# A change to a kernel

A Trainium2 kernel in raw Bass. Each change is traced through the code before it is run; then its result is given, and at the end why.

## The inputs

From the reference program:

~~~python
kernel_name = 'mk_vit_tower_d1_tok_img1024_r4_765c38'
~~~

The reference program's inputs, by name, type and shape:

~~~text
x: float32 [16, 3, 96, 96]
L0_tok_W: float32 [256, 768]
L0_tok_b: float32 [256]
L0_tok_class_token: float32 [1, 1, 256]
L0_tok_pos_embedding: float32 [1, 37, 256]
L0_attn_Wq: float32 [256, 1024]
L0_attn_bq: float32 [1024]
L0_attn_Wk: float32 [256, 1024]
L0_attn_bk: float32 [1024]
L0_attn_Wv: float32 [256, 1024]
L0_attn_bv: float32 [1024]
L0_attn_Wo: float32 [1024, 256]
L0_attn_bo: float32 [256]
L0_ffn_router_w: float32 [256, 8]
L0_ffn_router_b: float32 [8]
L0_ffn_w1: float32 [8, 256, 1024]
L0_ffn_b1: float32 [8, 1024]
L0_ffn_w2: float32 [8, 1024, 256]
L0_ffn_b2: float32 [8, 256]
~~~

## The kernel

This version passes the check below. Parts that the changes do not touch are left out, as marked.

~~~python
from contextlib import ExitStack
import concourse.bass as bass
from concourse import mybir
IMAGES, CHANNELS, SIDE, PATCH = 16, 3, 96, 16
GRID = SIDE // PATCH
SEQ = GRID * GRID + 1
TOKENS = IMAGES * SEQ
D = 256
DC = D // 128
PATCH_IN = CHANNELS * PATCH * PATCH
PC = PATCH_IN // 128
HEADS, HD = 16, 64
PAIRS = HEADS * HD // 128
EXPERTS, HIDDEN = 8, 1024
HC = HIDDEN // 128
CAP = -(-TOKENS * 5 // (EXPERTS * 4))
SLOTS = EXPERTS * CAP
HALF_SLOTS = SLOTS // 2
EMB_ROWS = SEQ + 2
TILES = [(s, min(128, TOKENS - s)) for s in range(0, TOKENS, 128)]
NT = len(TILES)
PER = 3
AT = [(s, min(PER * SEQ, TOKENS - s)) for s in range(0, TOKENS, PER * SEQ)]
W3 = PER * SEQ
HALF = TOKENS // 2
# ... lines 26 to 33 stand in the diff
    with ctx:
        def sem(name):
            return ctx.enter_context(nc.semaphore(name))
        arena = ctx.enter_context(nc.sbuf_tensor("arena", [128, 212736 // 4], f32))
        base = nc.sbuf_base - 212736
        at = [base]
# ... lines 40 to 44 left out
        def sb(name, shape, dt, offset=None):
            n_bytes = 2 if dt == bf16 else 4
            for n in shape[1:]:
                n_bytes *= n
            return nc.alloc_sbuf_tensor_at(name, shape, dt, offset=region(n_bytes) if offset is None else offset)
        EXPERT_BYTES = 4 * (DC * HIDDEN + HC * D)
# ... lines 51 to 54 left out
        r_qk = region(4 * 2 * PAIRS * TOKENS)
        r_e = region(4 * 4 * 8 * W3)
        r_lnT = region(4 * DC * TOKENS)
# ... lines 58 to 63 left out
        lnT_lo = sb("lnT_lo", [128, DC, TOKENS], f32r, r_own[0] + 2 * EXPERT_BYTES - 4 * DC * TOKENS)
        b2_sb = sb("b2_sb", [CAP, EXPERTS, D], f32, r_qkvw + EXPERT_BYTES)
        patches_sb = sb("patches_sb", [128, NT, PC, 128], f32, r_patch)
        wT_sb = sb("wT_sb", [128, PC, D], f32, r_patch + 4 * NT * PC * 128)
        v_sb = sb("v_sb", [W3, len(AT), 1024], f32, r_v)
        hidden_sb = sb("hidden_sb", [128, 2, HC, CAP], f32, r_v + EXPERT_BYTES)
# ... lines 70 to 76 stand in the diff
        x_lo = sb("x_lo", [128, NT, D], f32r, r_e + 4 * NT * D)
        oT_hi = sb("oT_hi", [128, PAIRS, TOKENS], f32r, r_ot)
        oT_lo = sb("oT_lo", [128, PAIRS, TOKENS], f32r, r_own[0])
# ... lines 80 to 86 stand in the diff
        hidden_lo = sb("hidden_lo", [128, 2, HC, CAP], f32r, r_v + EXPERT_BYTES)
        slot_at = [r_patch, r_qkvw, r_v, r_own[0], r_own[1], r_patch, r_qkvw, r_v]
        w1_sb = [sb(f"w1_{e}", [128, DC, HIDDEN], f32, slot_at[e]) for e in range(EXPERTS)]
        w2_sb = [sb(f"w2_{e}", [128, HC, D], f32, slot_at[e] + 4 * DC * HIDDEN) for e in range(EXPERTS)]
        w2_lo = [sb(f"w2_lo{e}", [128, HC, D], f32r, slot_at[e] + 4 * DC * HIDDEN) for e in range(EXPERTS)]
# ... lines 92 to 99 left out
        h_sb = sb("h_sb", [128, NT, D], f32)
        ln_sb = sb("ln_sb", [128, 3, D], f32)
        lnT_sb = sb("lnT_sb", [128, DC, TOKENS], f32, r_lnT)
        const_sb = sb("const_sb", [128, C_END], f32)
# ... lines 104 to 121 left out
        first = sb("first", [128, NT, EXPERTS], f32)
        chosen = sb("chosen", [128, NT, EXPERTS], bf16)
        chosen_upto = sb("chosen_upto", [128, NT, EXPERTS], bf16)
        slot = sb("slot", [128, NT, EXPERTS], f32)
        shifted = sb("shifted", [128, NT, EXPERTS], f32)
        gate_exp = sb("gate_exp", [128, NT, EXPERTS], f32)
# ... lines 128 to 135 stand in the diff
        slot_gate = sb("slot_gate", [CAP, EXPERTS], f32)
        bank = [ctx.enter_context(nc.psum_tensor(f"bank{i}", [128, 512], f32)) for i in range(8)]
        ident = const_sb[:, C_ID:C_ID + 128]
        ones = const_sb[:, C_ONE:C_ONE + 128]
# ... lines 140 to 145 stand in the diff
            "const_in emb_in bv_in bqk_in wo_in bo_in router_in b1_in b2_in")
        wT_in = [sem(f"wT_in{i}") for i in range(2)]
        patch0_in = [sem(f"patch0_in{i}") for i in range(2)]
        patches_in = [None] + [sem(f"patches_in{t}") for t in range(1, NT)]
# ... lines 150 to 159 stand in the diff
            "h_ready std_ready lnT_hi_ready lnT_ready qk0_ready exp_ready oT_ready pT_ready gate_exp_ready "
            "xe0_ready gate_rows_ready gelu_table gelu_ready")
        (zeros_ready, wo_hi_ready, oT_lo_ready, bf_ready, stats_ready, mv_ready, rstd_ready, ln_ready, lnT_lo_ready, w_hi_ready, v_ready, qk1_ready,
         max_ready, inv_ready, eT_ready, h2_ready, top_ready, top_at_ready, first_ready, chosen_ready, logits_ready,
         slot_ready, p_ready, shifted_ready, gate_sum_ready, gate_inv_ready, gates_ready, gate_hi_ready,
         gate_lo_ready, xe1_ready, slot_gate_hi_ready, slot_gate_ready, hidden_hi_ready, hidden_ready,
         y_biased, y_hi_ready, y_ready, out_ready) = sems(
            "zeros_ready wo_hi_ready oT_lo_ready bf_ready stats_ready mv_ready rstd_ready ln_ready lnT_lo_ready w_hi_ready v_ready qk1_ready "
            "max_ready inv_ready eT_ready h2_ready top_ready top_at_ready first_ready chosen_ready logits_ready "
# ... lines 169 to 174 stand in the diff
        EMBED_BANKS = range(NT)
        E_BANKS, OUT_BANK = [4, 5], 6
        WO_BANKS = [7, 7, 0, 7, 3]
        LNT2_BANKS = [1, 5, 1, 5, 5]
# ... lines 179 to 185 stand in the diff
        def score_bank(g, b):
            return bank[2 * (g % 2) + b]
        GROUPS = [(0, len(AT) - 1)] + [(0, a) for a in range(len(AT) - 1)] + [(1, a) for a in range(len(AT))]
        NG = len(GROUPS)
        QK_UNITS = [(pair, which, half) for pair in range(PAIRS) for which in range(2) for half in range(2)]
# ... lines 191 to 198 left out
        W_PIECES = [(i, c, half) for i in (2, 0, 1) for c in range(DC) for half in range(2)]
        V_PIECES = 4
        WO_PIECES = 4
        OUT_PARTS = [(0, 2, 0, 128), (2, 2, 256, 128), (4, 1, TILES[4][0], TILES[4][1])]
# ... lines 203 to 206 left out
        def _(sp):
            for i in range(2):
                cs = slice(i * PC // 2, (i + 1) * PC // 2)
                sp.dma_start(patches_sb[:, 0, cs, :], patches[:, 0, cs, :]).then_inc(patch0_in[i], 16)
            for t in range(1, NT):
                sp.dma_start(patches_sb[:, t, :, :], patches[:, t, :, :]).then_inc(patches_in[t], 16)
                if t == 1:
                    sp.dma_start(const_sb[:, :], consts).then_inc(const_in, 16)
            for i, w in ((2, wv), (0, wq), (1, wk)):
                sp.dma_start(w_raw[:, i, :, :], w.rearrange("(c p) n -> p c n", p=128)).then_inc(w_in[i], 16)
            sp.dma_start(wo_sb[:, :, :], wo.rearrange("(c p) n -> p c n", p=128)).then_inc(wo_in, 16)
            def load_expert(e):
                sp.dma_start(w1_sb[e][:, :, :], w1[e].rearrange("(c p) n -> p c n", p=128)).then_inc(expert_in[e], 16)
                sp.dma_start(w2_sb[e][:, :, :], w2[e].rearrange("(c p) n -> p c n", p=128)).then_inc(expert_in[e], 16)
            sp.wait_ge(patch_mm, NT)
            load_expert(0)
            sp.wait_ge(v_mm, 2 * len(AT))
            sp.wait_ge(qk_mm, len(QK_UNITS))
            load_expert(1)
            sp.dma_start(b2_sb[:, :, :], b2.unsqueeze(0).to_broadcast([CAP, EXPERTS, D])).then_inc(b2_in, 16)
            sp.wait_ge(pv_mm, NG)
            load_expert(2)
# ... lines 229 to 237 stand in the diff
                  .then_inc(out_sent, 16)
            sp.wait_ge(out_sent, 16 * len(OUT_PARTS))
        @block.gpsimd
# ... lines 241 to 246 stand in the diff
            pool.dma_start(bo_sb[:, :], bo.unsqueeze(0).to_broadcast([128, D])).then_inc(bo_in, 16)
            pool.dma_start(rw_sb[:, :, :], rw.rearrange("(c p) n -> p c n", p=128)).then_inc(router_in, 16)
            pool.dma_start(rb_sb[:, :], rb.unsqueeze(0)).then_inc(router_in, 16)
            pool.dma_start(b1_sb[:, :, :], b1).then_inc(b1_in, 16)
            for k, (i, c, half) in enumerate(W_PIECES):
# ... lines 252 to 258 left out
            for k in range(WO_PIECES):
                cs = slice(k * PAIRS // WO_PIECES, (k + 1) * PAIRS // WO_PIECES)
                pool.wait_ge(wo_hi_ready, k + 1)
                pool.tensor_tensor(wo_lo[:, cs, :], wo_sb[:, cs, :], wo_hi[:, cs, :].bitcast(f32),
                                   ALU.subtract).then_inc(wo_lo_ready, 1)
            pool.wait_ge(bo_in, 16)
            for t, (s, n) in enumerate(TILES):
                pool.wait_ge(ln_ready, t + 1)
                pool.tensor_tensor(h_sb[0:n, t, :], h_sb[0:n, t, :], bo_sb[0:n, :], ALU.add).then_inc(hb_ready, 1)
# ... lines 268 to 274 left out
            def low_x(t):
                n = TILES[t][1]
                pool.wait_ge(x_hi_ready, t + 1)
                pool.tensor_tensor(x_lo[0:n, t, :], ln_sb[0:n, (NT + t) % 3, :], x_hi[0:n, t, :].bitcast(f32),
                                   ALU.subtract).then_inc(x_lo_ready, 1)
            def sum_chosen(t):
                n = TILES[t][1]
                pool.wait_ge(chosen_ready, t + 1)
                if t == 0:
                    pool.tensor_copy(chosen_upto[:, 0, :], chosen[:, 0, :]).then_inc(upto_ready, 1)
                else:
                    pool.wait_ge(upto_ready, t)
                    pool.tensor_tensor(chosen_upto[:, t, :], chosen_upto[:, t - 1, :], chosen[:, t, :],
                                       ALU.add).then_inc(upto_ready, 1)
# ... lines 289 to 291 left out
            low_x(2)
            sum_chosen(1)
            low_x(3)
# ... lines 295 to 306 stand in the diff
                cs = slice(i * PC // 2, (i + 1) * PC // 2)
                act.dma_start(wT_sb[:, cs, :], wT[:, cs, :]).then_inc(wT_in[i], 16)
            act.dma_start(emb_sb[:, :], emb).then_inc(emb_in, 16)
            act.dma_start(sel_sb[:, :], emb_sel).then_inc(emb_in, 16)
# ... lines 311 to 314 left out
            def copy_lnT(i):
# ... lines 316 to 318 left out
                if i < NT:
                    act.activation(lnT_hi[:, :, s:s + n], src, ACT.Copy).then_inc(lnT_hi_ready, 1)
                else:
                    act.activation(lnT_sb[:, :, s:s + n], src, ACT.Copy).then_inc(lnT_ready, 1)
            act.wait_ge(const_in, 16)
            for t, (s, n) in enumerate(TILES):
                act.wait_ge(patch_mm, t + 1)
                act.activation(h_sb[0:n, t, :], bank[EMBED_BANKS[t]][0:n, 0:D], ACT.Copy).then_inc(h_ready, 1)
# ... lines 327 to 332 left out
            for u in range(EARLY):
                pair, which, half = QK_UNITS[u]
# ... lines 335 to 372 left out
            act.wait_ge(e_T, 2 * NG)
# ... lines 374 to 379 left out
            def high_w2(e):
# ... lines 381 to 383 left out
                elif e == 1:
                    act.wait_ge(dispatch_mm, NT)
                    act.wait_ge(x_lo_ready, NT)
                else:
                    act.wait_ge(down_mm, e - 1)
# ... lines 389 to 425 stand in the diff
                for q in range(2):
                    act.wait_ge(up_mm, 2 * e + q + 1)
                    for k in range(4):
# ... lines 429 to 439 stand in the diff
        def _(dve):
            def moments(i):
                t = i % NT
                n = TILES[t][1]
                dve.bn_stats(stats[0:n, i, :], h_sb[0:n, t, :]).then_inc(stats_ready, 1)
                dve.wait_ge(stats_ready, i + 1)
                dve.bn_aggr(mean_var[0:n, i, :], stats[0:n, i, :]).then_inc(mv_ready, 1)
            def normalise(i):
# ... lines 448 to 456 left out
                dve.tensor_scalar(ln_sb[0:n, i % 3, :], h_sb[0:n, t, :], mean_var[0:n, i, 0:1],
                                  rstd[0:n, i:i + 1], ALU.subtract, ALU.mult).then_inc(ln_ready, 1)
# ... lines 459 to 464 left out
            def weight_high(k):
                i, c, half = W_PIECES[k]
# ... lines 467 to 481 left out
            for u in range(2 * len(AT)):
                a, half = u // 2, u % 2
# ... lines 484 to 487 left out
                dve.tensor_tensor(v_sb[0:n, a, half * 512:(half + 1) * 512], bank[V_BANKS[u % 3]][0:n, :],
                                  bv_sb[0:n, half * 512:(half + 1) * 512], ALU.add).then_inc(v_ready, 1)
                if u == 1:
                    lnT_low(NT - 1)
                if u == 3:
                    dve.wait_ge(const_in, 16)
                    for j in range(4):
# ... lines 495 to 500 stand in the diff
            for k in range(WO_PIECES):
                cs = slice(k * PAIRS // WO_PIECES, (k + 1) * PAIRS // WO_PIECES)
# ... lines 503 to 533 left out
            def late_qk(u):
                if u is not None:
                    pair, which, half = QK_UNITS[u]
# ... lines 537 to 584 left out
            def choose(t):
# ... lines 586 to 592 left out
                dve.tensor_scalar(first[0:n, t, :], expert_no[0:n, :], top_at[0:n, t, 0:1], None,
                                  ALU.is_equal).then_inc(first_ready, 1)
                dve.wait_ge(first_ready, t + 1)
                dve.scalar_tensor_tensor(chosen[0:n, t, :], expert_no[0:n, :], top_at[0:n, t, 1:2],
                                         first[0:n, t, :], ALU.is_equal, ALU.add).then_inc(chosen_ready, 1)
                dve.tensor_copy(logits[0:n, t, :], now).then_inc(logits_ready, 1)
            def place(t):
# ... lines 600 to 602 left out
                dve.tensor_tensor(slot[0:n, t, :], bank[ROUTER_BANKS[t]][0:n, COUNT_COLS], chosen[0:n, t, :],
                                  ALU.mult).then_inc(slot_ready, 1)
                dve.wait_ge(slot_ready, t + 1)
# ... lines 606 to 612 stand in the diff
            normalise(NT + 3)
            place(0)
# ... lines 615 to 623 left out
            dve.tensor_tensor(shifted[:, :, :], logits[:, :, :], top8[:, :, 0:1].to_broadcast([128, NT, EXPERTS]),
                              ALU.subtract).then_inc(shifted_ready, 1)
            place(4)
            dve.wait_ge(gate_exp_ready, 1)
            dve.tensor_reduce(gate_sum[:, :], gate_exp[:, :, :], AX.X, ALU.add).then_inc(gate_sum_ready, 1)
            dve.wait_ge(gate_sum_ready, 1)
            dve.reciprocal(gate_inv[:, :], gate_sum[:, :]).then_inc(gate_inv_ready, 1)
            dve.wait_ge(gate_inv_ready, 1)
# ... lines 632 to 654 stand in the diff
                    cs = slice(q * HC // 2, (q + 1) * HC // 2)
                    dve.wait_ge(gelu_ready, 8 * e + 4 * (q + 1))
                    dve.tensor_copy(hidden_hi[:, e % 2, cs, :], hidden_sb[:, e % 2, cs, :]).then_inc(hidden_hi_ready, 1)
# ... lines 658 to 681 stand in the diff
                   .then_inc(out_ready, 1)
        @block.tensor
        def _(pe):
            mm = pe.matmul
            def embed(t):
# ... lines 687 to 697 left out
                mm(dst, sel_sb[:, s:s + n], emb_sb[:, :], start=False, stop=True).then_inc(patch_mm, 1)
            def transpose_ln(i):
# ... lines 700 to 710 left out
                for c in range(DC):
                    last = pe.transpose(lnT_bank(i)[:, c * 128:c * 128 + n], ln_sb[0:n, i % 3, c * 128:(c + 1) * 128],
                                        ident[0:n, 0:n])
                last.then_inc(ln_T, 1)
            def project_v(a):
                s, n = AT[a]
                pe.wait_ge(lnT_lo_ready, (s + n - 1) // 128 + 1)
                for half in range(2):
# ... lines 719 to 722 left out
                    for c in range(DC):
                        parts = ((lnT_hi, w_hi[:, 2, c, cols]), (lnT_hi, wv_lo[:, c, cols]), (lnT_lo, w_hi[:, 2, c, cols]))
                        for k, (x, w) in enumerate(parts):
                            last = mm(bank[V_BANKS[u % 3]][0:n, :], x[:, c, s:s + n], w,
                                      start=c == 0 and k == 0, stop=c == DC - 1 and k == 2)
                    last.then_inc(v_mm, 1)
            def project_qk(u):
                if u is None:
                    return
                pair, which, half = QK_UNITS[u]
# ... lines 733 to 744 left out
                for c in range(DC):
                    hi, lo = w_hi[:, which, c, rows], wqk_lo[pair // 4][:, which, c, lo_rows]
                    for k, (w, x) in enumerate(((hi, lnT_hi), (hi, lnT_lo), (lo, lnT_hi))):
                        last = mm(dst, w, x[:, c, tokens], start=c == 0 and k == 0, stop=c == DC - 1 and k == 2)
                last.then_inc(qk_mm, 1)
            pe.wait_ge(zeros_ready, 1)
            for _ in range(WARM_UP):
                last = mm(bank[7][:, :], zeros_bf[:, 0:128], zeros_bf[:, :], start=True, stop=True)
# ... lines 753 to 769 left out
            def scores(g):
# ... lines 771 to 780 left out
                for j in range(4):
                    for b, rows in enumerate(both):
                        last = mm(score_bank(g, b)[0:n, j * W3:j * W3 + n], qT_sb[rows, 4 * o + j, s:s + n],
# ... lines 784 to 786 left out
            def transpose_e(g):
                n = AT[GROUPS[g][1]][1]
                for b in range(2):
# ... lines 790 to 792 left out
                    for j in range(4):
                        last = pe.transpose(bank[E_BANKS[b]][0:n, j * W3:j * W3 + n], e_sb[0:n, g % 2, b, j, 0:n],
                                            ident[0:n, 0:n])
                    last.then_inc(e_T, 1)
            def weigh_v(g):
# ... lines 798 to 802 left out
                for j in range(4):
                    for b in range(2):
                        head = 2 * (4 * o + j) + b
                        last = mm(bank[OUT_BANK][64 * b:64 * b + 64, j * W3:j * W3 + n],
# ... lines 807 to 809 left out
            def project_out(t):
# ... lines 811 to 819 left out
                for c in range(PAIRS):
                    hi, lo = oT_hi[:, c, s:s + n], oT_lo[:, c, s:s + n]
                    for k, (x, w) in enumerate(((hi, wo_hi), (hi, wo_lo), (lo, wo_hi))):
                        last = mm(bank[WO_BANKS[t]][0:n, 0:D], x, w[:, c, :],
                                  start=c == 0 and k == 0, stop=c == PAIRS - 1 and k == 2)
                last.then_inc(wo_mm, 1)
            def route(t):
# ... lines 827 to 839 left out
                mm(dst, ones[0:1, 0:n], rb_sb[:, :], start=False, stop=True).then_inc(router_mm, 1)
            def count(t):
# ... lines 842 to 847 left out
                mm(dst, upto_bf[0:n, 0:n], chosen[0:n, t, :], start=t == 0, stop=True).then_inc(count_mm, 1)
            def dispatch(t):
                n = TILES[t][1]
                pe.wait_ge(p_ready, t + 1)
                pe.wait_ge(x_lo_ready, t + 1)
                for c in range(DC):
                    for half in range(2):
                        for part in (x_hi, x_lo):
                            last = mm(bank[XE_BANKS[c][half]][:, 0:HALF_SLOTS], part[0:n, t, c * 128:(c + 1) * 128],
# ... lines 857 to 871 stand in the diff
                    pe.wait_ge(bf_ready, 7)
                    pe.wait_ge(v_ready, 2 * len(AT))
# ... lines 874 to 903 left out
            weigh_v(NG - 1)
            project_out(3)
            transpose_ln(NT + 2)
            route(1)
# ... lines 908 to 918 stand in the diff
            pe.wait_ge(h2_ready, 4)
# ... lines 920 to 946 stand in the diff
                    pe.wait_ge(xe0_ready, e // 4 + 1)
                    pe.wait_ge(xe1_ready, 2)
                for q in range(2):
# ... lines 950 to 956 stand in the diff
                            last = mm(bank[UP_BANKS[q]][:, k * CAP:(k + 1) * CAP], w1_sb[e][:, c, hc * 128:(hc + 1) * 128],
                                      xe_sb[:, c, e, :], start=c == 0, stop=c == DC - 1)
# ... lines 959 to 965 stand in the diff
                    if c % (HC // 2) == 0:
                        k = c // (HC // 2)
# ... lines 968 to 970 left out
                    for k, (x, w) in enumerate(((hi, w2_hi[e % 2]), (hi, w2_lo[e]), (lo, w2_hi[e % 2]))):
                        last = mm(bank[DOWN_BANKS[e % 2]][0:CAP, 0:D], x, w[:, c, :],
# ... lines 973 to 1006 stand in the diff
    c = np.zeros((128, C_END), np.float32)
    c[:, C_ID:C_ID + 128] = np.eye(128)
    c[:, C_TRI:C_TRI + 128] = np.triu(np.ones((128, 128)))
    c[:, C_ONE:C_ONE + 128] = 1.0
# ... lines 1011 to 1016 stand in the diff
            c[row, C_ML:C_ML + W3][mine] = 1.0
            c[row, C_MR:C_MR + W3] = -BIG
            c[row, C_MR:C_MR + W3][mine] = 0.0
    sel = np.zeros((EMB_ROWS, IMAGES, SEQ), np.float32)
# ... lines 1021 to 1024 left out
def kernel(x, L0_tok_W, L0_tok_b, L0_tok_class_token, L0_tok_pos_embedding, L0_attn_Wq, L0_attn_bq, L0_attn_Wk,
# ... lines 1026 to 1035 left out
    consts, sel = constants()
    arrays = {
# ... lines 1038 to 1044 left out
        "bv": L0_attn_bv, "wo": L0_attn_Wo, "bo": L0_attn_bo, "rw": L0_ffn_router_w, "rb": L0_ffn_router_b,
        "w1": L0_ffn_w1, "b1": np.asarray(L0_ffn_b1).reshape(EXPERTS, HC, 128).transpose(2, 0, 1),
        "w2": L0_ffn_w2, "b2": L0_ffn_b2,
    }
    arrays = {k: np.ascontiguousarray(v) for k, v in arrays.items()}
# ... lines 1050 to 1055 stand in the diff
~~~

## The check

Each version is built for the chip and then run in the instruction-level simulator with its race detector on. The run must end, and the outputs must be finite and agree with the reference within bounds. A version can fail by a data race, a semaphore race, a deadlock, NaN or inf, wrong values, a read of memory that it has not written, or a refusal by the build. The simulator fills memory that was never written with NaN and refuses most reads of bytes that still belong to an earlier tile.

## Change 1, to the kernel above

~~~diff
--- before.py
+++ after.py
@@ -26,8 +26,12 @@
 EPS = 1e-5
 BIG = 2.0 ** 126
 WARM_UP = 9
-C_ID, C_TRI, C_ONE, C_SLOT, C_EXP, C_ML, C_MR, C_EPS, C_END = 0, 128, 256, 384, 480, 488, 600, 712, 720
-def build(nc, patches, wT, emb, emb_sel, consts, wq, wk, wv, bqk, bv, wo, bo, rw, rb, w1, b1, w2, b2, out):
+C_ID, C_TRI, C_ONE, C_SLOT, C_EXP, C_ML, C_MR, C_EPS, C_TOK, C_SPARE, C_END = 0, 128, 256, 384, 480, 488, 600, 712, 720, 730, 736
+NEAR = 1
+FAR = EXPERTS - NEAR
+ROWS = 96
+PARTS = 2 * EXPERTS + 2
+def build(nc, patches, wT, emb, emb_sel, consts, wq, wk, wv, bqk, bv, wo, bo, rw, rb, w1, b1, w2, b2, sums, out):
     f32, f32r, bf16, u32 = mybir.dt.float32, mybir.dt.float32r, mybir.dt.bfloat16, mybir.dt.uint32
     ALU, ACT, AX = mybir.AluOpType, mybir.ActivationFunctionType, mybir.AxisListType
     ctx = ExitStack()
@@ -70,7 +74,7 @@
         qT_sb = sb("qT_sb", [128, PAIRS, TOKENS], f32, r_qk)
         kT_sb = sb("kT_sb", [128, PAIRS, TOKENS], f32, r_qk + 4 * PAIRS * TOKENS)
         p_sb = sb("p_sb", [128, NT, EXPERTS, CAP], f32r, r_qk)
-        pT_sb = sb("pT_sb", [CAP, EXPERTS, TOKENS], f32r, r_qk + 4 * PAIRS * TOKENS)
+        pT_sb = sb("pT_sb", [CAP, TOKENS], f32r, r_qk + 4 * PAIRS * TOKENS)
         e_sb = sb("e_sb", [W3, 2, 2, 4, W3], f32, r_e)
         eT_sb = sb("eT_sb", [W3, 2, 2, 4, W3], f32, r_e + 4 * 16 * W3)
         x_hi = sb("x_hi", [128, NT, D], f32r, r_e)
@@ -80,7 +84,7 @@
         wo_hi = sb("wo_hi", [128, PAIRS, D], f32r, r_own[0] + 4 * PAIRS * TOKENS)
         xe_sb = sb("xe_sb", [128, DC, EXPERTS, CAP], f32, r_ot)
         y_at = r_ot + 4 * DC * SLOTS
-        y_sb = sb("y_sb", [CAP, 2, D], f32, y_at)
+        y_sb = sb("y_sb", [ROWS, 2, D], f32, y_at)
         y_hi = sb("y_hi", [CAP, 2, D], f32r, y_at + 4 * 2 * D)
         y_lo = sb("y_lo", [CAP, 2, D], f32r, y_at + 4 * 4 * D)
         hidden_hi = sb("hidden_hi", [128, 2, HC, CAP], f32r, y_at + 4 * 6 * D)
@@ -128,8 +132,13 @@
         gate_sum = sb("gate_sum", [128, NT], f32)
         gate_inv = sb("gate_inv", [128, NT], f32)
         gates = sb("gates", [128, NT, EXPERTS], f32)
-        gate_parts = sb("gate_parts", [128, NT, 2, EXPERTS], f32r)
-        gate_rows = sb("gate_rows", [2 * EXPERTS, EXPERTS, CAP], f32, r_e + 4 * 2 * NT * D)
+        gate_parts = sb("gate_parts", [128, NT, PARTS], f32r)
+        gate_rows = sb("gate_rows", [PARTS, EXPERTS, CAP], f32, r_e + 4 * 2 * NT * D)
+        token_low = sb("token_low", [CAP, EXPERTS], f32, r_lnT)
+        token = sb("token", [CAP, EXPERTS], f32, r_lnT + 32)
+        spare_row = sb("spare_row", [CAP, EXPERTS], f32, r_lnT + 64)
+        row_found = sb("row_found", [CAP, EXPERTS], f32, r_lnT + 96)
+        row_at = sb("row_at", [ROWS, EXPERTS], u32, r_lnT + 128)
         warm = sb("warm", [1, 1], f32)
         zeros_bf = sb("zeros_bf", [128, 512], bf16, r_e)
         slot_gate_hi = sb("slot_gate_hi", [CAP, EXPERTS], f32)
@@ -140,6 +149,8 @@
         slot_no = const_sb[:, C_SLOT:C_SLOT + CAP]
         expert_no = const_sb[:, C_EXP:C_EXP + EXPERTS]
         eps = const_sb[:, C_EPS:C_EPS + 1]
+        token_no = const_sb[:, C_TOK:C_TOK + 2 * NT].rearrange("p (t k) -> p t k", k=2)
+        spare = const_sb[:, C_SPARE:C_SPARE + 1]
         def sems(names):
             return [sem(n) for n in names.split()]
         const_in, emb_in, bv_in, bqk_in, wo_in, bo_in, router_in, b1_in, b2_in = sems(
@@ -150,10 +161,12 @@
         w_in = [sem(f"w_in{i}") for i in range(3)]
         expert_in = [sem(f"expert_in{e}") for e in range(EXPERTS)]
         out_sent = sem("out_sent")
+        sums_set, y_added = sems("sums_set y_added")
+        sums_in = [sem(f"sums_in{i}") for i in range(3)]
         (patch_mm, ln_T, v_mm, qk_mm, scores_mm, e_T, pv_mm, wo_mm, router_mm, count_mm, dispatch_mm, gate_mm,
-         gate_T, p_T, up_mm, down_mm, combine_mm, y_final) = sems(
+         gate_T, p_T, up_mm, down_mm, y_final) = sems(
             "patch_mm ln_T v_mm qk_mm scores_mm e_T pv_mm wo_mm router_mm count_mm dispatch_mm gate_mm "
-            "gate_T p_T up_mm down_mm combine_mm y_final")
+            "gate_T p_T up_mm down_mm y_final")
         warm_mm = sem("warm_mm")
         (h_ready, std_ready, lnT_hi_ready, lnT_ready, qk0_ready, exp_ready, oT_ready, pT_ready, gate_exp_ready,
          xe0_ready, gate_rows_ready, gelu_table, gelu_ready) = sems(
@@ -169,6 +182,8 @@
             "slot_ready p_ready shifted_ready gate_sum_ready gate_inv_ready gates_ready gate_hi_ready "
             "gate_lo_ready xe1_ready slot_gate_hi_ready slot_gate_ready hidden_hi_ready hidden_ready "
             "y_biased y_hi_ready y_ready out_ready")
+        (token_no_ready, token_low_ready, token_ready, spare_ready, row_found_ready, row_at_ready, y_gated, y_blank, row_blank_ready) = sems(
+            "token_no_ready token_low_ready token_ready spare_ready row_found_ready row_at_ready y_gated y_blank row_blank_ready")
         zero_ready, w_lo_ready, hb_ready, norm_ready, x_hi_ready, x_lo_ready, upto_ready, w2_hi_ready, w2_lo_ready, wo_lo_ready = sems(
             "zero_ready w_lo_ready hb_ready norm_ready x_hi_ready x_lo_ready upto_ready w2_hi_ready w2_lo_ready wo_lo_ready")
         V_BANKS, QK_BANKS, LATE_QK_BANK = [0, 1, 2], [3, 4, 7], 7
@@ -179,7 +194,8 @@
         ROUTER_BANKS = [4, 2, 4, 3, 4]
         LOGIT_COLS, COUNT_COLS = slice(0, EXPERTS), slice(EXPERTS, 2 * EXPERTS)
         XE_BANKS = [[0, 1], [2, 7]]
-        P_BANK, GATE_BANKS, GATE_T_BANK = 6, [3, 4], 3
+        P_BANK, GATE_BANKS = 6, [3, 2]
+        P_ROUNDS = [(0, 1, 2, 3), (4,)]
         UP_BANKS, DOWN_BANKS = [7, 4], [5, 6]
         def lnT_bank(i):
             return bank[5 + i % 2 if i < NT else LNT2_BANKS[i - NT]]
@@ -229,9 +245,19 @@
             sp.wait_ge(wo_mm, NT)
             load_expert(3)
             load_expert(4)
+            def set_sums(t):
+                s, n = TILES[t]
+                sp.wait_ge(h2_ready, t + 1)
+                sp.dma_start(sums[s:s + n, :], h_sb[0:n, t, :]).then_inc(sums_set, 16)
+            for t in range(NT):
+                set_sums(t)
             for e, used in ((5, 0), (6, 1), (7, 2)):
                 sp.wait_ge(down_mm, used + 1)
                 load_expert(e)
+            sp.wait_ge(y_added, 16 * FAR)
+            for i, (t, m, s, n) in enumerate(OUT_PARTS):
+                sp.dma_start(h_sb[0:n, t:t + m, :], sums[s:s + m * n, :].rearrange("(m p) n -> p m n", p=n))\
+                  .then_inc(sums_in[i], 16)
             for i, (t, m, s, n) in enumerate(OUT_PARTS):
                 sp.wait_ge(out_ready, i + 1)
                 sp.dma_start(out[s:s + m * n, :].rearrange("(m p) n -> p m n", p=n), h_sb[0:n, t:t + m, :])\
@@ -241,6 +267,9 @@
         def _(pool):
             pool.memset(logits[:, :, :], 0.0).then_inc(zero_ready, 1)
             pool.memset(top8[:, :, :], 0.0).then_inc(zero_ready, 1)
+            pool.memset(first[:, :, :], 0.0).then_inc(zero_ready, 1)
+            pool.memset(slot[:, :, :], 0.0).then_inc(zero_ready, 1)
+            pool.memset(chosen[:, :, :], 0.0).then_inc(zero_ready, 1)
             pool.wait_ge(const_in, 16)
             pool.dma_start(bv_sb[:, :], bv.unsqueeze(0).to_broadcast([W3, 1024])).then_inc(bv_in, 16)
             pool.dma_start(bqk_sb[:, :, :], bqk).then_inc(bqk_in, 16)
@@ -295,12 +324,27 @@
             sum_chosen(2)
             low_x(4)
             sum_chosen(3)
-            for e in range(EXPERTS):
+            def low_w2(e):
                 for k in range(2):
                     cs = slice(k * HC // 2, (k + 1) * HC // 2)
                     pool.wait_ge(w2_hi_ready, 2 * e + k + 1)
                     pool.tensor_tensor(w2_lo[e][:, cs, :], w2_sb[e][:, cs, :], w2_hi[e % 2][:, cs, :].bitcast(f32),
                                        ALU.subtract).then_inc(w2_lo_ready, 1)
+            def add_y(e):
+                pool.wait_ge(y_gated, e + 1)
+                if e == 0:
+                    pool.wait_ge(row_at_ready, 1)
+                    pool.wait_ge(sums_set, 16 * NT)
+                else:
+                    pool.wait_ge(y_added, 16 * e)
+                pool.indirect_dma_start(sums[:, :], bass.IndirectOffsetOnAxis(ap=row_at[:, e:e + 1], axis=0),
+                                        y_sb[:, e % 2, :], None, compute_op=ALU.add).then_inc(y_added, 16)
+            low_w2(0)
+            low_w2(1)
+            for e in range(2, EXPERTS):
+                add_y(e - 2)
+                low_w2(e)
+            add_y(FAR - 1)
         @block.scalar
         def _(act):
             for i in range(2):
@@ -389,37 +433,24 @@
                 for k in range(2):
                     cs = slice(k * HC // 2, (k + 1) * HC // 2)
                     act.activation(w2_hi[e % 2][:, cs, :], w2_sb[e][:, cs, :], ACT.Copy).then_inc(w2_hi_ready, 1)
-            def copy_pT(t, q):
-                s, n = TILES[t]
-                act.wait_ge(p_T, 2 * t + q + 1)
-                act.activation(pT_sb[:, 4 * q:4 * q + 4, s:s + n],
-                               bank[P_BANK][0:CAP, :].rearrange("p (e n) -> p e n", e=4)[:, :, 0:n],
-                               ACT.Copy).then_inc(pT_ready, 1)
-            copy_pT(0, 0)
+            def copy_pT(r):
+                s, n = TILES[P_ROUNDS[r][0]][0], sum(TILES[t][1] for t in P_ROUNDS[r])
+                act.wait_ge(p_T, r + 1)
+                act.activation(pT_sb[:, s:s + n], bank[P_BANK][0:CAP, 0:n], ACT.Copy).then_inc(pT_ready, 1)
             high_x(3)
             std_of(NT + 4)
-            copy_pT(0, 1)
             high_w2(0)
             copy_lnT(NT + 4)
             high_x(4)
-            for t, q in ((1, 0), (1, 1), (2, 0)):
-                copy_pT(t, q)
             act.wait_ge(shifted_ready, 1)
             act.activation(gate_exp[:, :, :], shifted[:, :, :], ACT.Exp).then_inc(gate_exp_ready, 1)
             act.wait_ge(b1_in, 16)
             act.activation(warm[:, :], b1_sb[0:1, 0, 0:1], ACT.Gelu).then_inc(gelu_table, 1)
-            copy_pT(2, 1)
             act.wait_ge(dispatch_mm, NT)
             for half in range(2):
                 act.activation(xe_sb[:, 0, 4 * half:4 * half + 4, :],
                                bank[XE_BANKS[0][half]][:, 0:HALF_SLOTS].rearrange("p (e c) -> p e c", e=4),
                                ACT.Copy).then_inc(xe0_ready, 1)
-            act.wait_ge(gate_mm, 1)
-            for half in range(2):
-                act.activation(gate_rows[:, 4 * half:4 * half + 4, :],
-                               bank[GATE_BANKS[half]][0:2 * EXPERTS, 0:HALF_SLOTS].rearrange("p (e c) -> p e c", e=4),
-                               ACT.Copy).then_inc(gate_rows_ready, 1)
-            copy_pT(3, 0)
             for e in range(EXPERTS):
                 if e >= 2:
                     act.wait_ge(down_mm, e - 1)
@@ -429,11 +460,14 @@
                         c = 4 * q + k
                         act.activation(hidden_sb[:, e % 2, c, :], bank[UP_BANKS[q]][:, k * CAP:(k + 1) * CAP],
                                        ACT.Gelu, bias=b1_sb[:, e, c:c + 1]).then_inc(gelu_ready, 1)
-                if e == 0:
-                    copy_pT(3, 1)
-                elif e == 1:
-                    copy_pT(4, 0)
-                    copy_pT(4, 1)
+                if e < len(P_ROUNDS):
+                    copy_pT(e)
+                if e == 1:
+                    for half in range(2):
+                        act.wait_ge(gate_mm, half + 1)
+                        act.activation(gate_rows[:, 4 * half:4 * half + 4, :],
+                                       bank[GATE_BANKS[half]][0:PARTS, 0:HALF_SLOTS].rearrange("p (e c) -> p e c", e=4),
+                                       ACT.Copy).then_inc(gate_rows_ready, 1)
                 if e + 1 < EXPERTS:
                     high_w2(e + 1)
         @block.vector
@@ -495,6 +529,7 @@
                         dve.tensor_copy(maskR[:, j, :], const_sb[:, C_MR:C_MR + W3]).then_inc(bf_ready, 1)
                     dve.tensor_copy(maskL[:, :], const_sb[:, C_ML:C_ML + W3]).then_inc(bf_ready, 1)
                     dve.tensor_copy(ones_bf[:, :], ones).then_inc(bf_ready, 1)
+                    dve.tensor_copy(gate_parts[:, :, 2 * EXPERTS:PARTS], token_no).then_inc(token_no_ready, 1)
                     dve.tensor_copy(upto_bf[:, :], const_sb[:, C_TRI:C_TRI + 128]).then_inc(bf_ready, 1)
             dve.wait_ge(wo_in, 16)
             dve.wait_ge(w_lo_ready, len(W_PIECES))
@@ -606,7 +641,7 @@
                 dve.tensor_tensor(p_sb[0:n, t, :, :], slot_no[0:n, :].unsqueeze(1).to_broadcast([n, EXPERTS, CAP]),
                                   slot[0:n, t, :].unsqueeze(2).to_broadcast([n, EXPERTS, CAP]),
                                   ALU.is_equal).then_inc(p_ready, 1)
-            dve.wait_ge(zero_ready, 2)
+            dve.wait_ge(zero_ready, 5)
             choose(0)
             residual(3)
             choose(1)
@@ -632,23 +667,35 @@
             dve.tensor_tensor(gates[:, :, :], gate_exp[:, :, :],
                               gate_inv[:, :].unsqueeze(2).to_broadcast([128, NT, EXPERTS]), ALU.mult).then_inc(gates_ready, 1)
             dve.wait_ge(gates_ready, 1)
-            dve.tensor_copy(gate_parts[:, :, 0, :], gates[:, :, :]).then_inc(gate_hi_ready, 1)
+            dve.tensor_copy(gate_parts[:, :, 0:EXPERTS], gates[:, :, :]).then_inc(gate_hi_ready, 1)
             dve.wait_ge(gate_hi_ready, 1)
-            dve.tensor_tensor(gate_parts[:, :, 1, :], gates[:, :, :], gate_parts[:, :, 0, :].bitcast(f32),
-                              ALU.subtract).then_inc(gate_lo_ready, 1)
+            dve.tensor_tensor(gate_parts[:, :, EXPERTS:2 * EXPERTS], gates[:, :, :],
+                              gate_parts[:, :, 0:EXPERTS].bitcast(f32), ALU.subtract).then_inc(gate_lo_ready, 1)
             dve.wait_ge(dispatch_mm, NT)
             for half in range(2):
                 dve.tensor_copy(xe_sb[:, 1, 4 * half:4 * half + 4, :],
                                 bank[XE_BANKS[1][half]][:, 0:HALF_SLOTS].rearrange("p (e c) -> p e c", e=4))\
                    .then_inc(xe1_ready, 1)
-            dve.wait_ge(gate_T, 1)
-            picked = bank[GATE_T_BANK][0:CAP, 0:EXPERTS * 2 * EXPERTS]
-            step_e = 2 * EXPERTS + 1
-            dve.tensor_copy(slot_gate_hi[:, :], picked[:, 0::step_e]).then_inc(slot_gate_hi_ready, 1)
-            dve.wait_ge(slot_gate_hi_ready, 1)
-            dve.tensor_tensor(slot_gate[:, :], slot_gate_hi[:, :], picked[:, EXPERTS::step_e], ALU.add)\
-               .then_inc(slot_gate_ready, 1)
-            dve.wait_ge(slot_gate_ready, 1)
+            def slot_gates():
+                dve.wait_ge(gate_T, 1)
+                picked = bank[GATE_BANKS[0]][0:CAP, 0:EXPERTS * PARTS]
+                dve.tensor_copy(slot_gate_hi[:, :], picked[:, 0::PARTS + 1]).then_inc(slot_gate_hi_ready, 1)
+                dve.tensor_copy(token_low[:, :], picked[:, 2 * EXPERTS::PARTS]).then_inc(token_low_ready, 1)
+                dve.wait_ge(slot_gate_hi_ready, 1)
+                dve.tensor_tensor(slot_gate[:, :], slot_gate_hi[:, :], picked[:, EXPERTS::PARTS + 1], ALU.add)\
+                   .then_inc(slot_gate_ready, 1)
+                dve.wait_ge(token_low_ready, 1)
+                dve.tensor_tensor(token[:, :], token_low[:, :], picked[:, 2 * EXPERTS + 1::PARTS], ALU.add)\
+                   .then_inc(token_ready, 1)
+                dve.wait_ge(token_ready, 1)
+                dve.tensor_scalar(spare_row[:, :], token[:, :], 0.0, spare[0:CAP, :], ALU.is_equal, ALU.mult)\
+                   .then_inc(spare_ready, 1)
+                dve.wait_ge(spare_ready, 1)
+                dve.scalar_tensor_tensor(row_found[:, :], token[:, :], -1.0, spare_row[:, :], ALU.add, ALU.add)\
+                   .then_inc(row_found_ready, 1)
+                dve.wait_ge(row_found_ready, 1)
+                dve.wait_ge(row_blank_ready, 1)
+                dve.tensor_copy(row_at[0:CAP, :], row_found[:, :]).then_inc(row_at_ready, 1)
             dve.wait_ge(b2_in, 16)
             def split_hidden(e):
                 for q in range(2):
@@ -658,24 +705,34 @@
                     dve.wait_ge(hidden_hi_ready, 2 * e + q + 1)
                     dve.tensor_tensor(hidden_lo[:, e % 2, cs, :], hidden_sb[:, e % 2, cs, :],
                                       hidden_hi[:, e % 2, cs, :].bitcast(f32), ALU.subtract).then_inc(hidden_ready, 1)
+            dve.memset(y_sb[64:ROWS, :, :], 0.0).then_inc(y_blank, 1)
             split_hidden(0)
+            dve.tensor_scalar(row_at[:, :], ones[0:ROWS, 0:EXPERTS], spare[0:ROWS, :], -1.0, ALU.mult, ALU.add)\
+               .then_inc(row_blank_ready, 1)
             for e in range(EXPERTS):
                 if e + 1 < EXPERTS:
                     split_hidden(e + 1)
                 dve.wait_ge(down_mm, e + 1)
-                if e >= 2:
-                    dve.wait_ge(y_ready, e - 1)
-                dve.tensor_tensor(y_sb[:, e % 2, :], bank[DOWN_BANKS[e % 2]][0:CAP, 0:D], b2_sb[:, e, :],
+                if e == 0:
+                    dve.wait_ge(y_blank, 1)
+                elif e >= 2:
+                    dve.wait_ge(y_added, 16 * (e - 1))
+                dve.tensor_tensor(y_sb[0:CAP, e % 2, :], bank[DOWN_BANKS[e % 2]][0:CAP, 0:D], b2_sb[:, e, :],
                                   ALU.add).then_inc(y_biased, 1)
+                if e == 0:
+                    slot_gates()
+                    dve.wait_ge(slot_gate_ready, 1)
+                gate = slot_gate[:, e:e + 1]
                 dve.wait_ge(y_biased, e + 1)
-                if e >= 2:
-                    dve.wait_ge(combine_mm, e - 1)
-                dve.tensor_scalar(y_hi[:, e % 2, :], y_sb[:, e % 2, :], slot_gate[:, e:e + 1], None,
-                                  ALU.mult).then_inc(y_hi_ready, 1)
-                dve.wait_ge(y_hi_ready, e + 1)
-                dve.scalar_tensor_tensor(y_lo[:, e % 2, :], y_sb[:, e % 2, :], slot_gate[:, e:e + 1],
+                if e < FAR:
+                    dve.tensor_scalar(y_sb[0:CAP, e % 2, :], y_sb[0:CAP, e % 2, :], gate, None, ALU.mult).then_inc(y_gated, 1)
+                    continue
+                dve.tensor_scalar(y_hi[:, e % 2, :], y_sb[0:CAP, e % 2, :], gate, None, ALU.mult).then_inc(y_hi_ready, 1)
+                dve.wait_ge(y_hi_ready, e - FAR + 1)
+                dve.scalar_tensor_tensor(y_lo[:, e % 2, :], y_sb[0:CAP, e % 2, :], gate,
                                          y_hi[:, e % 2, :].bitcast(f32), ALU.mult, ALU.subtract).then_inc(y_ready, 1)
             for i, (t, m, s, n) in enumerate(OUT_PARTS):
+                dve.wait_ge(sums_in[i], 16)
                 dve.wait_ge(y_final, i + 1)
                 dve.tensor_tensor(h_sb[0:n, t:t + m, :], h_sb[0:n, t:t + m, :],
                                   bank[i][0:n, 0:m * D].rearrange("p (m n) -> p m n", m=m), ALU.add)\
@@ -857,15 +914,31 @@
                                       p_sb[0:n, t, 4 * half:4 * half + 4, :].rearrange("p e c -> p (e c)"),
                                       start=t == 0 and part is x_hi, stop=t == NT - 1 and part is x_lo)
                 last.then_inc(dispatch_mm, 1)
-            def transpose_p(t, q):
-                n = TILES[t][1]
-                pe.wait_ge(p_ready, t + 1)
-                if t or q:
-                    pe.wait_ge(pT_ready, 2 * t + q)
-                for k in range(4):
-                    last = pe.transpose(bank[P_BANK][0:CAP, k * 128:k * 128 + n],
-                                        p_sb[0:n, t, 4 * q + k, :].bitcast(f32), ident[0:n, 0:n])
+            def transpose_p(r):
+                if r:
+                    pe.wait_ge(pT_ready, r)
+                at = 0
+                for t in P_ROUNDS[r]:
+                    n = TILES[t][1]
+                    last = pe.transpose(bank[P_BANK][0:CAP, at:at + n], p_sb[0:n, t, FAR, :].bitcast(f32), ident[0:n, 0:n])
+                    at += n
                 last.then_inc(p_T, 1)
+            def slot_gate_rows():
+                pe.wait_ge(slot_ready, NT)
+                pe.wait_ge(gate_lo_ready, 1)
+                pe.wait_ge(token_no_ready, 1)
+                for half in range(2):
+                    for t, (s, n) in enumerate(TILES):
+                        last = mm(bank[GATE_BANKS[half]][0:PARTS, 0:HALF_SLOTS], gate_parts[0:n, t, :],
+                                  p_sb[0:n, t, 4 * half:4 * half + 4, :].rearrange("p e c -> p (e c)"),
+                                  start=t == 0, stop=t == NT - 1)
+                    last.then_inc(gate_mm, 1)
+            def slot_gate_cols():
+                pe.wait_ge(gate_rows_ready, 2)
+                for e in range(EXPERTS):
+                    last = pe.transpose(bank[GATE_BANKS[0]][0:CAP, e * PARTS:(e + 1) * PARTS], gate_rows[:, e, :],
+                                        ident[0:PARTS, 0:PARTS])
+                last.then_inc(gate_T, 1)
             for step in range(NG):
                 if step == 0:
                     project_qk(late_unit(0, 0))
@@ -908,11 +981,8 @@
             count(0)
             project_out(4)
             transpose_ln(NT + 3)
-            pe.wait_ge(oT_lo_ready, NG)
-            transpose_p(0, 0)
             route(2)
             count(1)
-            transpose_p(0, 1)
             route(3)
             transpose_ln(NT + 4)
             pe.wait_ge(slot_ready, 2)
@@ -920,27 +990,13 @@
             pe.wait_ge(lnT_ready, 3)
             dispatch(0)
             count(2)
-            transpose_p(1, 0)
             dispatch(1)
             count(3)
             route(4)
-            transpose_p(1, 1)
             dispatch(2)
-            transpose_p(2, 0)
             count(4)
             dispatch(3)
-            transpose_p(2, 1)
             dispatch(4)
-            pe.wait_ge(slot_ready, NT)
-            pe.wait_ge(gate_lo_ready, 1)
-            for half in range(2):
-                for t, (s, n) in enumerate(TILES):
-                    last = mm(bank[GATE_BANKS[half]][0:2 * EXPERTS, 0:HALF_SLOTS],
-                              gate_parts[0:n, t, :, :].rearrange("p a e -> p (a e)"),
-                              p_sb[0:n, t, 4 * half:4 * half + 4, :].rearrange("p e c -> p (e c)"),
-                              start=t == 0, stop=t == NT - 1)
-            last.then_inc(gate_mm, 1)
-            transpose_p(3, 0)
             def up(e):
                 pe.wait_ge(expert_in[e], 32)
                 if e % 4 == 0:
@@ -950,7 +1006,7 @@
                     if e >= 1:
                         pe.wait_ge(gelu_ready, 8 * (e - 1) + 4 * (q + 1))
                     elif q == 1:
-                        pe.wait_ge(gate_rows_ready, 2)
+                        pe.wait_ge(slot_ready, NT)
                     for k in range(4):
                         hc = 4 * q + k
                         for c in range(DC):
@@ -959,7 +1015,7 @@
                     last.then_inc(up_mm, 1)
             def down(e):
                 if e == 1:
-                    pe.wait_ge(pT_ready, 2 * NT)
+                    pe.wait_ge(pT_ready, len(P_ROUNDS))
                 if e >= 2:
                     pe.wait_ge(y_biased, e - 1)
                 for c in range(HC):
@@ -973,34 +1029,28 @@
                                   start=c == 0 and k == 0, stop=c == HC - 1 and k == 2)
                 last.then_inc(down_mm, 1)
             def combine(e):
-                pe.wait_ge(y_ready, e + 1)
-                if e == 0:
+                pe.wait_ge(y_ready, e - FAR + 1)
+                if e == FAR:
                     pe.wait_ge(xe0_ready, 2)
                 for t, (s, n) in enumerate(TILES):
                     for part in (y_hi, y_lo):
-                        last = mm(bank[t // 2][0:n, (t % 2) * D:(t % 2 + 1) * D], pT_sb[:, e, s:s + n], part[:, e % 2, :],
-                                  start=e == 0 and part is y_hi and t % 2 == 0,
+                        last = mm(bank[t // 2][0:n, (t % 2) * D:(t % 2 + 1) * D], pT_sb[:, s:s + n], part[:, e % 2, :],
+                                  start=e == FAR and part is y_hi and t % 2 == 0,
                                   stop=e == EXPERTS - 1 and part is y_lo and (t % 2 == 1 or t == NT - 1),
                                   skip_group_check=True)
                     if e == EXPERTS - 1 and (t % 2 == 1 or t == NT - 1):
                         last.then_inc(y_final, 1)
-                if e < EXPERTS - 1:
-                    last.then_inc(combine_mm, 1)
             up(0)
-            transpose_p(3, 1)
-            for e in range(EXPERTS):
-                last = pe.transpose(bank[GATE_T_BANK][0:CAP, e * 2 * EXPERTS:(e + 1) * 2 * EXPERTS], gate_rows[:, e, :],
-                                    ident[0:2 * EXPERTS, 0:2 * EXPERTS])
-            last.then_inc(gate_T, 1)
+            transpose_p(0)
             up(1)
-            transpose_p(4, 0)
+            slot_gate_rows()
+            transpose_p(1)
             down(0)
-            transpose_p(4, 1)
+            slot_gate_cols()
             for e in range(1, EXPERTS):
                 if e + 1 < EXPERTS:
                     up(e + 1)
                 down(e)
-                combine(e - 1)
             combine(EXPERTS - 1)
 def constants():
     import numpy as np
@@ -1011,6 +1061,10 @@
     c[:, C_SLOT:C_SLOT + CAP] = np.arange(1, CAP + 1)
     c[:, C_EXP:C_EXP + EXPERTS] = np.arange(EXPERTS)
     c[:, C_EPS] = EPS
+    for t in range(NT):
+        c[:, C_TOK + 2 * t] = np.arange(1, 129)
+        c[:, C_TOK + 2 * t + 1] = 128 * t
+    c[:, C_SPARE] = TOKENS + 1 + np.arange(128)
     for i in range(PER):
         mine = slice(i * SEQ, (i + 1) * SEQ)
         for row in (i, 64 + i):
@@ -1050,6 +1104,7 @@
     nc = bacc.Bacc("TRN2", target_bir_lowering=False, num_devices=1)
     args = [nc.dram_tensor(k, a.shape, mybir.dt.from_np(a.dtype), kind="ExternalInput").ap() for k, a in arrays.items()]
     out = nc.dram_tensor("out", (TOKENS, D), mybir.dt.float32, kind="ExternalOutput").ap()
-    build(nc, *args, out)
+    sums = nc.dram_tensor("sums", (TOKENS + ROWS, D), mybir.dt.float32, kind="Internal").ap()
+    build(nc, *args, sums, out)
     r = run_bass_kernel_spmd(nc, [arrays], core_ids=[0])
     return r.results[0]["out"].reshape(IMAGES, SEQ, D)
~~~

### Trace

1. The diff, in order.
- Constants: `C_TOK`=720, `C_SPARE`=730, `C_END`=736; `NEAR`=1, `FAR`=7, `ROWS`=96, `PARTS`=18; new DRAM `sums`.
- `pT_sb` shrinks to [CAP, TOKENS]; `y_sb` gets 96 partitions; `gate_parts` and `gate_rows` get 18 parts; five small tiles are placed over `r_lnT`.
- Semaphores: `combine_mm` leaves; `sums_set`, `y_added`, `sums_in` and nine DVE ones arrive.
- Banks: `GATE_BANKS` becomes [3, 2]; `P_ROUNDS` is new.
- SP: `set_sums`, then a reload of `h_sb`.
- Pool: three memsets, and `add_y` by indirect accumulate.
- ACT: `copy_pT` by round; `gate_rows` copied at e == 1.
- DVE: token numbers, `slot_gates`, blank rows, gating in place.
- PE: `transpose_p`, `slot_gate_rows`, `slot_gate_cols`; `combine` only for expert 7.
- Host: `C_TOK` and `C_SPARE` columns; `sums` has TOKENS + ROWS rows.

2. Sizes. TOKENS = 16*37 = 592, CAP = 93, HALF_SLOTS = 372, NT = 5 with a last tile of 80. `const_sb` grows 64 bytes and `gate_parts` 40 bytes per partition; the other new tiles lie in existing regions. `gate_rows` starts at r_e+10240 and takes 2976 bytes, ending at 13216 of 14208. It fits. The constant columns are 720..729 and 730, inside 736.

3. Do the small tiles overwrite live `lnT_sb`? The first write there is `row_at`, after `split_hidden(0)`, which waits `gelu_ready` 8. GELU follows `up(0)`, and PE issues that after `route(4)`, the last reader. The Trainium skill's TensorE page states that matmuls complete in program order. The overlay is free.

4. Bank 2 for `GATE_BANKS[1]`: it held XE columns of chunk 1. `up(0)` waits `xe1_ready` 2 before `slot_gate_rows` starts, so DVE has read them. Bank 3 held tile 3 routing and tile 4 of project_out; `slot_ready` NT follows those DVE reads. Bank 4 for `up(0)` q=1 now waits `slot_ready` NT, the last DVE read of ROUTER_BANKS[4]. All closed.

5. The removed `pe.wait_ge(oT_lo_ready, NG)` protected bank 6. `transpose_p(0)` now comes after `up(0)`. That has waited `slot_ready` NT, later on DVE than the attention work, and `xe0_ready` 1, later on ACT than its copies. The old readers of bank 6 are finished.
Round 0 writes columns 0..511 and round 1 waits `pT_ready` 1, then writes 0..79. `down(1)` uses bank 6 after `pT_ready` 2.

6. Can the new order deadlock? PE: up(0), transpose_p(0), up(1), slot_gate_rows, transpose_p(1), down(0), slot_gate_cols. `transpose_p(1)` needs `copy_pT(0)`, which ACT reaches after expert 0's GELU. ACT at e=1 needs up(1), p_T 2 and gate_mm 2, all issued before down(0). `slot_gate_cols` needs `gate_rows_ready` 2, with ACT free to give it. DVE at e=0 waits down_mm 1 and then gate_T 1, issued next by PE. down(2) needs y_biased 1, given before `slot_gates`. Pool runs add_y(0), low_w2(2), add_y(1), low_w2(3); add_y(1) needs y_gated 2 from down(1), which needs only low_w2(1). At the tail, add_y(5) needs down(5), before low_w2(7). SP's experts 5 to 7 wait behind h2_ready, produced long before. No cycle.

7. Gate columns. Expert e occupies columns 18e..18e+17 of 144. `0::19` picks 0, 19, ..., 133: eight values. `8::19` ends at 141; `16::18` ends at 142; `17::18` ends at 143. All match [93, 8]. Each token sum has one PSUM input. The token values 1..128 and 0..512 are short integers, and the one-hot `p_sb` picks one of each. `gate_parts` token columns are written with `token_no_ready`, which PE waits for.

8. Row numbers. A filled slot gives token-1, in 0..591. An empty slot p gives -1 + 593 + p = 592+p, at most 684. Rows 93..95 give 685..687 from the blank write. `sums` has 688 rows, so no bounds are crossed and no index repeats within one DMA. The Trainium skill's DMA page requires unique destinations for an accumulating scatter; they are unique. DVE orders blank before `row_at[0:CAP]` by `row_blank_ready`.

9. `y_sb` rows 93..95 are read by the DMA. `dve.memset(y_sb[64:ROWS, :, :], 0.0)` writes both buffers, and the e == 0 write waits `y_blank`. Partition start 64 is legal. The buffer lies over `oT_hi`, whose readers in project_out finished before dispatch, which DVE waited for.

10. Reuse of `y_sb`: at e=2 DVE waits y_added 16, so buffer 0 was sent; at e=7 it waits 96, so add_y(5) has left buffer 1. `add_y(e)` waits `16 * e` first, so only one accumulate is in flight, which also avoids the lost update the same skill page warns of. SP reloads after 16*7 = 112, with one `sums_in` semaphore per DMA. Overwriting `h_sb` is safe: add_y(0) waited `sums_set` 80, so those reads ended.

11. Who writes `sums` rows 592..687 before the accumulate reads them? `set_sums` writes only rows 0..591 (s+n ends at 592). Thus the spare rows are read, added to and written back without an initial value. If DRAM is NaN-filled, they stay NaN. The reload takes `sums[s:s + m * n]`, ending at 592, so such values cannot reach `out`. Whether the accumulate's own read of unwritten DRAM is refused is not shown by the code; it remains the open risk.

12. `combine(7)`: `y_ready` 1, `start` on e == FAR for even t, clearing each bank, so odd t overwrites. Bank 2 was drained under `gate_rows_ready` 2; banks 0 and 1 under `xe0_ready`. y_final counts 3, matching OUT_PARTS. DVE adds expert 7 to the reloaded sum of residual and experts 0..6, each added once. The new pool memsets finish before `choose` by `zero_ready` 5.

13. Weighing: orderings, shapes and values close. The riskiest access is the accumulate into spare rows of `sums`; its contents are kept from the output by the reload's bound at row 592. The forecast is a pass, with a read of unwritten spare rows as the likeliest failure.

Verdict before the run: it passes the check (chance of passing: 66 in 100).

### Result

The version passed the check. It also gave the right result on a Trainium2 chip.

## Why change 1 passed

A near version failed with a data race:

~~~text
RaceCondition: Serialization hazard (Pool instruction with Q7 core 4 writing SBUF partitions 64-79 then Pool instruction with Q7 core 0 writing SBUF partitions 64-79): the earlier instruction is Pool instruction #70 and engine Pool is only synchronized with Pool instructions through #68 when the current instruction issues; two Q7 cores both reading, or both writing, the same 16 SBUF partitions at the same time can corrupt data and hang the Pool engine (seen on trn2 hardware). Make the Pool engine wait for the earlier instruction's completion before it issues the current one.
Earlier instruction:
[cut]
~~~

From that version to this one:

~~~diff
--- before.py
+++ after.py
@@ -325,5 +325,4 @@
             low_x(4)
             sum_chosen(3)
-            pool.memset(y_sb[64:ROWS, :, :], 0.0).then_inc(y_blank, 1)
             def low_w2(e):
                 for k in range(2):
@@ -707,4 +706,5 @@
                     dve.tensor_tensor(hidden_lo[:, e % 2, cs, :], hidden_sb[:, e % 2, cs, :],
                                       hidden_hi[:, e % 2, cs, :].bitcast(f32), ALU.subtract).then_inc(hidden_ready, 1)
+            dve.memset(y_sb[64:ROWS, :, :], 0.0).then_inc(y_blank, 1)
             split_hidden(0)
             dve.tensor_scalar(row_at[:, :], ones[0:ROWS, 0:EXPERTS], spare[0:ROWS, :], -1.0, ALU.mult, ALU.add)\
~~~

The easiest place to break was the blanking of `y_sb` rows 64 to 95. The near version did it on Pool: `pool.memset(y_sb[64:ROWS, :, :], 0.0)` directly after `sum_chosen(3)`. A Pool instruction counts its Q7 cores from its operand's start partition, so this memset's core 0 writes partitions 64-79. `sum_chosen(3)` writes all 128 partitions of `chosen_upto[:, t, :]` from partition 0, so its core 4 writes 64-79. The bytes differ, but the message says two cores writing the same 16 partitions at once can corrupt data and hang Pool.

No line made Pool wait for that add. Pool's last self-wait was `pool.wait_ge(upto_ready, t)` with t = 3, which covers `sum_chosen(2)`. With `low_x(4)` between, that likely matches "through #68" and makes `sum_chosen(3)` #70; the message as printed names no source line.

In the passing version `dve.memset(y_sb[64:ROWS, :, :], 0.0)` does the work, so no printed Pool compute operand starts away from partition 0. `dve.wait_ge(y_blank, 1)` orders it before the first biased write, and `y_gated` then leads Pool to its scatter. The rule comes from the message; the GPSIMD page adds that consecutive Pool instructions are no barrier between cores.

The trace in hindsight. Step 9 met the deciding line and gave its `y_blank` order and the dead `oT_hi`, but never asked why the memset is on DVE; the Pool core hazard went unexamined. Steps 8, 10 and 11 carry the rest of the pass. False: step 6, down(1) "needs only low_w2(1)"; it also waits `pT_ready` for `len(P_ROUNDS)` = 2, which ACT's `copy_pT(1)` gives, so no cycle follows. Step 11's doubt is settled: reading unwritten spare rows of `sums` (685 to 687 in every scatter, and 592+p for each empty slot p) was not refused, and the chip output was right. Step 3 names `route(4)` as last reader of `lnT_sb` on lines left out.

To carry over. When a Pool compute instruction with an operand starting away from partition 0 is added, check its Q7 core-to-partition map against the preceding Pool instructions and look for a completion wait between them, even if the bytes differ.
